# A change to a kernel

A Trainium2 kernel in raw Bass. Each change is traced through the code before it is run; then its result is given, and at the end why.

## The inputs

From the reference program:

~~~python
kernel_name = 'mk_flamingo_gated_d1_seqx_r4_5d6da5'
~~~

The reference program's inputs, by name, type and shape:

~~~text
x: float32 [4, 1024, 256]
ctx_1024: float32 [4, 154, 256]
g_xattn: float32 [1]
g_ffn: float32 [1]
L0_xattn_Wk: float32 [256, 256]
L0_xattn_Wv: float32 [256, 256]
L0_xattn_Wq: float32 [256, 256]
L0_xattn_Wo: float32 [256, 256]
L0_xattn_p_params: float32 [16, 9]
L0_ffn_gate_w: float32 [8, 256]
L0_ffn_correction_bias: float32 [8]
L0_ffn_Wg: float32 [8, 256, 128]
L0_ffn_Wu: float32 [8, 256, 128]
L0_ffn_Wd: float32 [8, 128, 256]
L0_ffn_Wg_s: float32 [256, 128]
L0_ffn_Wu_s: float32 [256, 128]
L0_ffn_Wd_s: float32 [128, 256]
~~~

## The kernel

This version passes the check below. Parts that the changes do not touch are left out, as marked.

~~~python
from contextlib import ExitStack
import concourse.bass as bass
import numpy as np
from concourse import mybir
F32 = mybir.dt.float32
F32R = mybir.dt.float32r
ALU = mybir.AluOpType
ACT = mybir.ActivationFunctionType
AX_X = mybir.AxisListType.X
P = 128
B, S, D = 4, 1024, 256
KL = 154
KPAD = 160
H, HD = 16, 16
DIST = 4
KM = P - DIST
K1 = KL - KM
E, I = 8, 128
NT = S // P
C = D // P
HALF = 512
NSTK = H // 2
PAIR = 2 * KL
NG = H // 4
# ... lines 25 to 29 left out
ROW = 64
KQ = 3 * HD
KS = KQ + 2
# ... lines 33 to 41 left out
def constants():
# ... lines 43 to 61 left out
    for name, n in (("lower4", 4), ("lower8", E)):
        a, b = np.divmod(np.arange(n * n)[None], n)
# ... lines 64 to 66 left out
def attention(nc, outer, ctx, x1, tg, t):
    def sb(name, shape, dt=F32, where=ctx):
        return where.enter_context(nc.sbuf_tensor(name, shape, dt))
    def sem(name):
        return outer.enter_context(nc.semaphore(name))
# ... lines 72 to 81 stand in the diff
    vb = sb("vb", [P, NG, 4, 32], where=outer)
    ex = sb("ex", [P, NEX, HALF], where=outer)
    raw = sb("raw", [P, NG, HALF], where=outer)
    dent = sb("dent", [P, H * HALF // P], where=outer)
    at = sb("at", [P, 2, HALF], where=outer)
# ... lines 87 to 89 left out
    xth, xtl = sb("xth", [P, C, HALF], F32R), sb("xtl", [P, C, HALF], F32R)
    qh, ql = sb("qh", [P, C, HALF], F32R), sb("ql", [P, C, HALF], F32R)
    kp = sb("kp", [P, C, KL])
    kh, kl = sb("kh", [P, C, KL], F32R), sb("kl", [P, C, KL], F32R)
    q_buf = {i: sb(f"qs{i}", [P, NSTK, HALF], F32R) for i in (0, 2)}
    d0 = [sb(f"d0{part}", [P, H, P], F32R) for part in ("h", "l")]
    d0s = [sb(f"d0s{part}", [P, H, 32], F32R) for part in ("h", "l")]
    d1 = [sb(f"d1{part}", [P, H, 32], F32R) for part in ("h", "l")]
# ... lines 98 to 108 left out
    idr = sb("idr", [P, P], F32R)
# ... lines 110 to 112 left out
    q_buf[1] = sb("qs1", [P, NSTK, HALF], F32R)
    k_buf = [sb(f"ks{i}", [P, NSTK, KL], F32R) for i in range(2)]
    k2 = sb("k2", [P, NSTK, P], F32R)
    vs = sb("vs", [P, D + 64])
    mx, nm = sb("mx", [P, TU, H]), sb("nm", [P, TU, 2 * H])
    mt = sb("mt", [2 * H, HALF], F32R)
    raw_first = sb("raw_first", [P, NG, HALF])
    raws = (raw_first, raw)
    wq = raw[:, 0, :].rearrange("p (c d) -> p c d", c=C)
    q_d = nc.dram_tensor("q_d", (NU, 2, P, C * HALF), F32).ap()
    k_d = nc.dram_tensor("k_d", (B, 2, P, C * KL), F32).ap()
# ... lines 124 to 134 stand in the diff
    xT_ps, xT_hi, work_free = sem("xT_ps"), sem("xT_hi"), sem("work_free")
    k_ps, kh_s, kl_s, v_ps = sem("k_ps"), sem("k_hi"), sem("k_lo"), sem("v_ps")
    q_ps, q_hi = sem("q_ps"), sem("q_hi")
    qd_out, kd_out = sem("q_stored"), sem("k_stored")
    qs_in, ks_in, ms_in = sem("qs_in"), sem("ks_in"), sem("ms_in")
    k2_s, v_s = sem("k2"), sem("v")
    sm_ps, mx_s = sem("scores_ps"), sem("mx")
    r_ps, relc_s, d_s = sem("rel_ps"), sem("relc"), sem("d")
    nmh_s, nm_s, mT_ps, mT_s = sem("nm_hi"), sem("nm"), sem("mT_ps"), sem("mT")
    st_ps, exp_s, pva_ps, pv_ps, raw_s = sem("sT_ps"), sem("exp"), sem("pva_ps"), sem("pv_ps"), sem("raw")
# ... lines 145 to 162 stand in the diff
        if u > 0:
            work_uses += [("y", u - 1, 0), ("y", u - 1, 1)]
    work_uses += [("y", NU - 1, 0), ("y", NU - 1, 1)]
    USE = {use: i for i, use in enumerate(work_uses)}
    def bank(*use):
        return W[USE[use] % 2]
    def freed(*use):
        return USE[use] + 1
# ... lines 171 to 173 left out
    def kept(u):
        return raws[u % 2]
    def qs(u):
        return q_buf[u % RQ]
# ... lines 178 to 184 stand in the diff
        eng.wait_ge(raw_s, NG * NU)
    def residual_done(eng):
        eng.wait_ge(work_free, len(work_uses))
    def sync(sp, load_weights):
        for dst, src in ((cst[:], t["cst"][:, 0:NKEPT]), (raw[:, 1, 0:P], t["cst"][:, NKEPT:NKEPT + P])):
            sp.dma_start(dst, src).then_inc(w_in, 16)
        sp.dma_start(x1[:, 0:TU, :], t["x"][0][:, 0:TU, :]).then_inc(x_first, 16)
        for dst, src in ((raw[:, 0, :], t["wq"].rearrange("p c d -> p (c d)")), (rel[:], t["rel"]), (gates[:], t["gates"])):
            sp.dma_start(dst, src).then_inc(w_in, 16)
        sp.dma_start(ctxb[:], t["ctx"][0]).then_inc(c_in, 16)
        sp.dma_start(wk[:], t["wk"]).then_inc(wk_in, 16)
        sp.dma_start(x1[:, TU:NT, :], t["x"][0][:, TU:NT, :]).then_inc(x_in[0], 16)
        sp.dma_start(wv[:], t["wv"]).then_inc(kv_in, 16)
        sp.dma_start(wo[:], t["wo"]).then_inc(kv_in, 16)
        def q_store(u, part):
            sp.dma_start(q_d[u, part], (qh, ql)[part][:].rearrange("p c n -> p (c n)").bitcast(F32)).then_inc(qd_out, 16)
# ... lines 201 to 239 stand in the diff
        def reciprocals_in(u):
# ... lines 241 to 304 stand in the diff
        def rstd_of(u):
            pool.wait_ge(mv_s, TU * (u + 1))
            nc.gpsimd.tensor_tensor(veps[:], mv[:, :, 1], con("eps"), ALU.add).then_inc(veps_s, 1)
            pool.wait_ge(veps_s, u + 1)
            if u > 0:
# ... lines 310 to 316 stand in the diff
        def values(b):
            pool.wait_ge(work_free, freed("v", b))
            if b > 0:
                pool.wait_ge(pv_ps, NG * 2 * b)
            nc.gpsimd.tensor_copy(va[:, :, 0:HD], vs[:, 0:D].rearrange("p (h d) -> p h d", h=H)).then_inc(v_s, 1)
            strip = con("strip").unsqueeze(1).unsqueeze(3).broadcast_to([P, NG, 4, HD])
            nc.gpsimd.tensor_tensor(vb[:, :, :, 0:HD], strip,
                                    vs[:, D:D + 64].rearrange("p (g d) -> p g d", g=NG).unsqueeze(2)
                                    .broadcast_to([P, NG, 4, HD]), ALU.mult).then_inc(v_s, 1)
        def rotated(b):
            n = 5 * b
            pool.wait_ge(relc_s, b + 1)
            shape = [P, 2 * H, 4, DIST]
            rot = con("rot").rearrange("p (r d) -> p r d", r=4).unsqueeze(1).broadcast_to(shape)
            nc.gpsimd.tensor_tensor(rotc[:], relc[:].unsqueeze(2).broadcast_to(shape), rot, ALU.mult).then_inc(rel_step, 1)
            pool.wait_ge(rel_step, n + 1)
            nc.gpsimd.tensor_tensor(rotc[:, :, :, 0:2], rotc[:, :, :, 0:2], rotc[:, :, :, 2:4], ALU.add).then_inc(rel_step, 1)
            pool.wait_ge(rel_step, n + 2)
            nc.gpsimd.tensor_tensor(relr[:], rotc[:, :, :, 0], rotc[:, :, :, 1], ALU.add).then_inc(rel_step, 1)
            pool.wait_ge(rel_step, n + 3)
            nc.gpsimd.tensor_copy(relr_h[:], relr[:]).then_inc(rel_step, 1)
            pool.wait_ge(rel_step, n + 4)
# ... lines 339 to 345 stand in the diff
                    part[:, tile * H:(tile + 1) * H, :].unsqueeze(2).broadcast_to([P, H, width // 4, 4]),
                    con(band).rearrange("p (a r) -> p a r", r=4).unsqueeze(1).broadcast_to([P, H, width // 4, 4]),
                    ALU.mult).then_inc(d_s, 1)
            def masked(out, causal, width):
                nc.gpsimd.tensor_tensor(out[:], out[:], con(causal).unsqueeze(1).broadcast_to([P, H, width]),
                                        ALU.add).then_inc(d_s, 1)
            pool.wait_ge(rel_step, 5 * b + 5)
            banded(d1[0], relr_h, 1, "band1", 32)
            pool.wait_ge(d_s, NDS * b + 1)
            masked(d1[0], "causal1", 32)
            banded(d1[1], relr_l, 1, "band1", 32)
            banded(d0[0], relr_h, 0, "band0", P)
            pool.wait_ge(d_s, NDS * b + 4)
            masked(d0[0], "causal0", P)
            banded(d0[1], relr_l, 0, "band0", P)
            pool.wait_ge(d_s, NDS * b + 6)
            for part in range(2):
                nc.gpsimd.tensor_copy(d0s[part][:, :, 0:DIST], d0[part][:, :, KM:P]).then_inc(d_s, 1)
        def unit(u):
            b = u // 2
            ahead = u < NU - 2
            if u % 2 == 0 and u > 0:
# ... lines 368 to 381 stand in the diff
        rstd_of(2)
        for u in range(NU):
            unit(u)
        return lambda: divide(NU - 2), lambda: divide(NU - 1)
    def scalar(act):
        act.wait_ge(w_in, 5 * 16)
        nc.scalar.activation(tg[:], gates[:], ACT.Tanh).then_inc(g_set, 1)
        nc.scalar.copy(idr[:], raw[:, 1, 0:P]).then_inc(const_set, 1)
# ... lines 390 to 393 left out
        def k_hi(b):
            act.wait_ge(work_free, freed("k", b))
            if b > 0:
                act.wait_ge(kd_out, 32 * b)
            nc.scalar.copy(kh[:], kp[:]).then_inc(kh_s, 1)
# ... lines 399 to 403 left out
                    act.wait_ge(r_ps, u // 2 + 1)
            nc.scalar.copy(qh[:, m, :], bank("q", u, m)[:]).then_inc(q_hi, 1)
        def short_chunk(b, a):
# ... lines 407 to 419 stand in the diff
                act.wait_ge(at_s, 2 * (u - 1))
            nc.scalar.copy(kept(u)[:, g, :], OT[:]).then_inc(raw_s, 1)
        def exponential(u, i):
            group = NG * u + i // 5
            n = NI * u + i
            short = i % 5 == 4
            if short and group > 0:
# ... lines 427 to 436 stand in the diff
                exponential(u, i)
                if i in (0, 1) and u % 2 == 0 and u > 0:
                    short_chunk(u // 2, i)
# ... lines 440 to 443 left out
                if ahead and i in X_HI:
                    x_hi(u + 2, X_HI.index(i))
                if ahead and i == K_HI and u % 2 == 0:
# ... lines 447 to 463 stand in the diff
    def vector(dve):
        dve.wait_ge(pool_set, 2)
        nc.vector.memset(va[:, :, HD:HD + 1], 1.0)
# ... lines 467 to 479 stand in the diff
            if u > 0:
                dve.wait_ge(veps_s, u)
                dve.wait_ge(xn_s, TU * u)
            for i in range(TU):
                nc.vector.bn_aggr(mv[:, i, :], stats[:, i, :]).then_inc(mv_s, 1)
        def normalised(u):
            dve.wait_ge(rstd_s, u + 1)
            if u > 0:
                dve.wait_ge(xT_ps, 2 * u)
            for i in range(TU):
                nc.vector.tensor_scalar(xn[:, i, :], x1[:, TU * u + i, :], mv[:, i, 0:1], rstd[:, i:i + 1],
                                        ALU.subtract, ALU.mult).then_inc(xn_s, 1)
        def x_lo(u, c):
            dve.wait_ge(xT_hi, 2 * u + c + 1)
            nc.vector.tensor_tensor(xtl[:, c, :], bank("x", u, c)[:], xth[:, c, :], ALU.subtract).then_inc(work_free, 1)
        def q_lo(u, m):
# ... lines 496 to 498 left out
            nc.vector.tensor_tensor(ql[:, m, :], bank("q", u, m)[:], qh[:, m, :], ALU.subtract).then_inc(work_free, 1)
        def k_in(b):
            dve.wait_ge(k_ps, b + 1)
            if b > 0:
                dve.wait_ge(kl_s, b)
            nc.vector.tensor_scalar(kp[:], bank("k", b)[:, 0:C * KL].rearrange("p (c k) -> p c k", c=C),
                                    rel[:, 2 * DIST:], None, ALU.add).then_inc(work_free, 1)
        def k_lo(b):
            dve.wait_ge(kh_s, b + 1)
            if b > 0:
                dve.wait_ge(kd_out, 32 * b)
            nc.vector.tensor_tensor(kl[:], kp[:], kh[:], ALU.subtract).then_inc(kl_s, 1)
        def rel_out(b):
            dve.wait_ge(r_ps, b + 1)
            if b > 0:
                dve.wait_ge(rel_step, 5 * (b - 1) + 1)
            for tile in range(2):
                done = nc.vector.tensor_copy(
                    relc[:, tile * H:(tile + 1) * H, :].rearrange("p (s a) d -> p a s d", a=2),
                    bank("r", b)[:, tile * ROW:(tile + 1) * ROW].rearrange("p (a s d) -> p a s d", a=2, s=NSTK))
                if tile == 1:
                    done.then_inc(relc_s, 1)
            dve.wait_ge(relc_s, b + 1)
            nc.vector.nop().then_inc(work_free, 1)
        def v_in(b):
            dve.wait_ge(v_ps, b + 1)
            if b > 0:
                dve.wait_ge(v_s, 2 * b)
            nc.vector.tensor_copy(vs[:], bank("v", b)[:, 0:D + 64]).then_inc(work_free, 1)
        def maximum(u, f):
# ... lines 529 to 553 stand in the diff
        def reciprocals(u):
            dve.wait_ge(den_in, 16 * (u + 1))
            nc.vector.reciprocal(dent[:], dent[:]).then_inc(rden_s, 1)
        def residual(u, pr):
            dve.wait_ge(y_ps, 2 * u + pr + 1)
            tile = TU * u + 2 * pr
            xs = x1[:, tile:tile + 2, :]
            nc.vector.scalar_tensor_tensor(xs, bank("y", u, pr)[:].rearrange("p (t d) -> p t d", t=2), tg[:, 0:1], xs,
                                           ALU.mult, ALU.add).then_inc(work_free, 1)
        def unit(u):
            ahead = u < NU - 2
# ... lines 565 to 572 stand in the diff
                    k_lo(u // 2 + 1)
                if ahead and i in X_LO:
                    x_lo(u + 2, X_LO.index(i))
                if ahead and i in Q_LO:
                    q_lo(u + 2, Q_LO.index(i))
                if i == RECIP and u > 0:
                    reciprocals(u - 1)
                if i == RV_OUT and ahead:
                    if u % 2:
                        v_in(u // 2 + 1)
                    else:
                        rel_out(u // 2 + 1)
                if u < NU - 3 and i in STATS:
                    tile_stats(u + 3, (2 * STATS.index(i), 2 * STATS.index(i) + 1))
                    if i == STATS[1]:
                        norm_stats(u + 3)
# ... lines 589 to 594 left out
        dve.wait_ge(x_first, 16)
# ... lines 596 to 599 left out
        nc.vector.scalar_tensor_tensor(wql[:], wq, SCALE, wqh[:], ALU.mult, ALU.subtract).then_inc(wq_set, 1)
        normalised(0)
# ... lines 602 to 604 left out
        nc.vector.tensor_tensor(relm[:], reld[:].unsqueeze(1).broadcast_to([P, 8, DIST]),
                                con("block").unsqueeze(2).broadcast_to([P, 8, DIST]), ALU.mult).then_inc(rel_set, 1)
        dve.wait_ge(rel_set, 2)
        nc.vector.tensor_copy(relh[:], relm[:]).then_inc(rel_set, 1)
        dve.wait_ge(rel_set, 3)
# ... lines 610 to 637 stand in the diff
        def residuals(u):
            for pr in range(2):
                residual(u, pr)
        return lambda: reciprocals(NU - 1), lambda: residuals(NU - 2), lambda: residuals(NU - 1)
    def tensor(pe):
        pe.wait_ge(const_set, 1)
        pe.wait_ge(wq_set, 2)
        ident = idr[:].bitcast(F32)
        def work(*use):
            if USE[use] > 1:
                pe.wait_ge(work_free, USE[use] - 1)
            return bank(*use)
        def transposes(u, c):
            w = work("x", u, c)
            pe.wait_ge(xn_s, TU * (u + 1))
            for j in range(TU):
                last_one = nc.tensor.transpose(w[:, j * P:(j + 1) * P], xn[:, j, c * P:(c + 1) * P], ident)
            last_one.then_inc(xT_ps, 1)
        def keys(b):
            pe.wait_ge(c_in, 16 * (b + 1))
            w = work("k", b)
            for m in range(2):
                for c in range(C):
                    last_one = nc.tensor.matmul(w[:, m * KL:(m + 1) * KL], wk[:, c, m * P:(m + 1) * P], ctxb[:, c, 0:KL],
                                                start=(c == 0), stop=(c == C - 1))
            last_one.then_inc(k_ps, 1)
        def values_in(b):
# ... lines 665 to 668 left out
            for j in range(4):
                for c in range(C):
                    last_one = nc.tensor.matmul(w[32 * j:32 * j + 32, D:D + 64], ctxb[:, c, KM:KM + 32],
                                                wv[:, c, :].rearrange("p (g j d) -> p g j d", g=NG, j=4)[:, :, j, :],
                                                start=(c == 0), stop=(c == C - 1))
            last_one.then_inc(v_ps, 1)
        def queries(u, m, pieces=range(C)):
            for c in pieces:
                if c == 0:
                    pe.wait_ge(work_free, freed("x", u, 1))
                    work("q", u, m)
                w = bank("q", u, m)
                for k, (wa, xa) in enumerate(((wql, xth), (wqh, xtl), (wqh, xth))):
                    last_one = nc.tensor.matmul(w[:], wa[:, c, m * P:(m + 1) * P], xa[:, c, :],
                                                start=(c == 0 and k == 0), stop=(c == C - 1 and k == 2))
                if c == C - 1:
                    last_one.then_inc(q_ps, 1)
        def relative(b):
            u = 2 * b
            pe.wait_ge(work_free, freed("q", u, 1))
            w = work("r", b)
            for tile in range(2):
                for m in range(2):
                    for k, (qa, ra) in enumerate(((ql, relh), (qh, rell), (qh, relh))):
                        col = tile * ROW + m * 8 * DIST
                        last_one = nc.tensor.matmul(w[:, col:col + 8 * DIST], qa[:, m, tile * P:(tile + 1) * P],
                                                    ra[:].rearrange("p s d -> p (s d)"), start=(k == 0), stop=(k == 2))
            last_one.then_inc(r_ps, 1)
        def fill(u, f):
            h, b = u % 2, u // 2
            tile, sp = fill_of(h, f)
# ... lines 700 to 728 stand in the diff
            for j in range(TU):
                last_one = nc.tensor.transpose(w[0:32, j * P:(j + 1) * P], nm[:, j, :], ident)
            last_one.then_inc(mT_ps, 1)
        def added(out, keys, q, corrections):
            for part in corrections:
# ... lines 734 to 762 stand in the diff
                                            start=(k == 0), stop=(k == 1))
            if h == 0:
                heads = slice(4 * g, 4 * g + 4)
                added(out, P, slice(KM, P), [part[:, heads, :] for part in d0s])
                last_one = added(out, P, slice(P, 2 * P), [part[:, heads, :] for part in d1])
            last_one.then_inc(st_ps, 1)
        def values(u, g, short):
            n = NI * u + 5 * g
            pe.wait_ge(exp_s, n + 4 + short)
            if not short:
                if u > 0 or g > 0:
# ... lines 774 to 780 stand in the diff
                last_one.then_inc(pva_ps, 1)
            else:
                q0 = KM if u % 2 == 0 else 0
                nc.tensor.matmul(OT[:, q0:HALF], vb[:, g, :, :].rearrange("p j d -> p (j d)"),
                                 ex[:, (n + 4) % NEX, q0:HALF], start=False, stop=True, skip_group_check=True)\
                    .then_inc(pv_ps, 1)
        def project(u, pr):
            pe.wait_ge(at_s, 2 * (u + 1))
            if u == 0 and pr == 0:
                pe.wait_ge(kv_in, 2 * 16)
            w = work("y", u, pr)
            for k in range(2):
                j = 2 * pr + k
                for g in range(2):
                    last_one = nc.tensor.matmul(w[:, k * D:(k + 1) * D], at[:, g, j * P:(j + 1) * P], wo[:, g, :],
                                                start=(g == 0), stop=(g == 1))
            last_one.then_inc(y_ps, 1)
        def unit(u):
# ... lines 799 to 818 stand in the diff
                    if u % 2:
                        values_in(b + 1)
                    else:
                        relative(b + 1)
                if i == NFILL + 1 and u < NU - 1:
                    max_T(u + 1)
                if i in (18, 19) and 0 < u < NU - 1:
# ... lines 826 to 835 stand in the diff
            transposes(1, c)
        pe.wait_ge(kv_in, 2 * 16)
        values_in(0)
        for m in range(2):
            queries(1, m)
        for f in range(NFILL):
            fill(0, f)
# ... lines 843 to 852 left out
def experts(nc, ctx, x1, tg, t, out, attend):
    (attend_sync, attend_gpsimd, attend_scalar, attend_vector, attend_tensor, scores_done, exp_done, raw_done,
     residual_done) = attend
    def sb(name, shape, dt=F32):
        return ctx.enter_context(nc.sbuf_tensor(name, shape, dt))
    def sem(name):
        return ctx.enter_context(nc.semaphore(name))
# ... lines 860 to 877 left out
    rows = sb("rows", [32 + E, HALF])
# ... lines 879 to 891 left out
    R = 3
    sg = sb("sg", [P, R, HALF])
    hh, hl = sb("hh", [P, R, HALF], F32R), sb("hl", [P, R, HALF], F32R)
    def bank(name):
        return ctx.enter_context(nc.psum_tensor(name, [P, HALF], F32))
# ... lines 897 to 899 left out
    PU = [bank("pu0"), bank("pu1")]
    w_in, c_in = [sem(f"wx_in{e}") for e in range(NE1)], sem("const_in")
    w_hi, w_lo, gst_s, tab_s = sem("wx_hi"), sem("wx_lo"), sem("router_set"), sem("tables_set")
    stat_s, mv_s, veps_s, rstd_s, xn_s = sem("stat_b"), sem("mv_b"), sem("veps_b"), sem("rstd_b"), sem("xn_b")
    t_ps, t_hi, misc_free = sem("xT_ps_b"), sem("xT_hi_b"), sem("misc_free")
    gl_ps, lgT_s, lg_ps, sc_s = sem("router_ps"), sem("router_out"), sem("logits_ps"), sem("scores_set")
    route, ct_ps = sem("route_step"), sem("cwT_ps")
# ... lines 907 to 913 left out
    RG = 2
# ... lines 915 to 954 left out
    def _(pool):
# ... lines 956 to 960 left out
        def rstd_of(n):
            pool.wait_ge(mv_s, TB * (n + 1))
            nc.gpsimd.tensor_tensor(veps[:], mv[:, :, 1], con("eps"), ALU.add).then_inc(veps_s, 1)
            pool.wait_ge(veps_s, n + 1)
            nc.gpsimd.tensor_tensor(rstd[:], veps[:], con("mhalf"), ALU.pow).then_inc(rstd_s, 1)
# ... lines 966 to 1028 left out
    def _(dve):
# ... lines 1030 to 1041 left out
        def norm_stats(n):
            for i in range(TB):
                nc.vector.bn_stats(stats[:, i, :], x1[:, n * TB + i, :]).then_inc(stat_s, 1)
            dve.wait_ge(stat_s, TB * (n + 1))
            dve.nop().then_inc(waited, 1)
            for i in range(TB):
                nc.vector.bn_aggr(mv[:, i, :], stats[:, i, :]).then_inc(mv_s, 1)
        def normalised(n):
            dve.wait_ge(rstd_s, n + 1)
            dve.wait_ge(t_ps, 2 * n)
            for i in range(TB):
                nc.vector.tensor_scalar(xn[:, i, :], x1[:, n * TB + i, :], mv[:, i, 0:1], rstd[:, i:i + 1],
                                        ALU.subtract, ALU.mult).then_inc(xn_s, 1)
        def x_lo(n, slot, chunks=range(C)):
            for c in chunks:
                dve.wait_ge(t_hi, 2 * n + c + 1)
                nc.vector.tensor_tensor(xl[:, slot, c, :], PM[:], xh[:, slot, c, :], ALU.subtract).then_inc(misc_free, 1)
# ... lines 1059 to 1062 left out
        def routing(n, part):
            at = [0 if part == 0 else 8]
# ... lines 1065 to 1106 left out
        def product(k, i):
# ... lines 1108 to 1110 left out
            done = nc.vector.tensor_tensor(sg[:, i % R, :], PU[i % RG][:], sg[:, i % R, :], ALU.mult)
# ... lines 1112 to 1169 left out
    def _(pe):
# ... lines 1171 to 1178 left out
        def transposes(n, chunks=range(C)):
            for c in chunks:
                pe.wait_ge(misc_free, 4 * n + c + 1)
                if c == 0:
                    pe.wait_ge(xn_s, TB * (n + 1))
                for j in range(TB):
                    last = nc.tensor.transpose(PM[:, j * P:(j + 1) * P], xn[:, j, c * P:(c + 1) * P], ident)
                last.then_inc(t_ps, 1)
# ... lines 1187 to 1219 left out
        def down(k, i):
# ... lines 1221 to 1225 left out
            for j in range(TB):
                q = slice(j * P, (j + 1) * P)
                y = PY[j // 2][:, (j % 2) * D:(j % 2 + 1) * D]
                for s, (ha, wa) in enumerate(split3((hh, hl), (wxh, wxl))):
                    last = nc.tensor.matmul(y, ha[:, i % R, q], wa[:, e, 2 * C * I:XW],
                                            start=(e == 0 and s == 0 and j % 2 == 0), stop=(e == NE1 - 1 and s == 2),
                                            skip_group_check=True)
# ... lines 1233 to 1261 left out
def program(nc, t, out):
    with ExitStack() as outer:
        x1 = outer.enter_context(nc.sbuf_tensor("x1", [P, B * NT, D], F32))
# ... lines 1265 to 1268 left out
def kernel(x, ctx_1024, g_xattn, g_ffn, L0_xattn_Wk, L0_xattn_Wv, L0_xattn_Wq, L0_xattn_Wo, L0_xattn_p_params,
# ... lines 1270 to 1273 left out
    def rows(w):
# ... lines 1275 to 1282 left out
    for at, many, one in ((0, L0_ffn_Wg, L0_ffn_Wg_s), (C * I, L0_ffn_Wu, L0_ffn_Wu_s)):
# ... lines 1284 to 1310 left out
~~~

## The check

Each version is built for the chip and then run in the instruction-level simulator with its race detector on. The run must end, and the outputs must be finite and agree with the reference within bounds. A version can fail by a data race, a semaphore race, a deadlock, NaN or inf, wrong values, a read of memory that it has not written, or a refusal by the build. The simulator fills memory that was never written with NaN and refuses most reads of bytes that still belong to an earlier tile.

## Change 1, to the kernel above

~~~diff
--- before.py
+++ after.py
@@ -72,10 +72,10 @@
     TU = NT // 2
     NU = 2 * B
     NI = 20
-    NEV = 3 * NG
     NFILL = TU * NSTK // 2
     NEX = 9
     RQ = 3
+    RM = 3
     gates = sb("gates", [P, 2], where=outer)
     wo = sb("wo", [P, 2, D], where=outer)
     va = sb("va", [P, H, 32], where=outer)
@@ -124,11 +124,11 @@
     den_d = nc.dram_tensor("den_d", (4, NG * HALF), F32).ap()
     rden_d = nc.dram_tensor("rden_d", (4, NG * HALF), F32).ap()
     W = [ctx.enter_context(nc.psum_tensor(f"work{i}", [P, HALF], F32)) for i in range(2)]
-    SM = ctx.enter_context(nc.psum_tensor("smax", [P, 2, HALF], F32))
-    ST = ctx.enter_context(nc.psum_tensor("sT", [P, 3, HALF], F32))
+    SM = ctx.enter_context(nc.psum_tensor("smax", [P, 3, HALF], F32))
+    ST = ctx.enter_context(nc.psum_tensor("sT", [P, 2, HALF], F32))
     OT = ctx.enter_context(nc.psum_tensor("oT", [P, HALF], F32))
     x_in, w_in, c_in = [sem(f"x_in{i}") for i in range(B)], sem("w_in"), sem("ctx_in")
-    wk_in, kv_in, x_first, fill_in = sem("wk_in"), sem("wv_wo_in"), sem("x_first_half_in"), sem("fill_in")
+    wk_in, kv_in, x_first, zero_s = sem("wk_in"), sem("wv_wo_in"), sem("x_first_half_in"), sem("q_zeroed")
     const_set, pool_set, wq_set, rel_set = sem("const_set"), sem("pool_set"), sem("wq_set"), sem("rel_set")
     rel_step, g_set = sem("rel_step"), sem("g_set")
     stat_s, mv_s, veps_s, rstd_s, xn_s = sem("stat"), sem("mv"), sem("veps"), sem("rstd"), sem("xn")
@@ -145,18 +145,20 @@
     shift_in, den_out, den_in, rden_s, rden_out, rden_in = sem("shift_in"), sem("den_out"), sem("den_in"), sem("rden"), sem("rden_out"), sem("rden_in")
     at_s, y_ps = sem("at"), sem("y_ps")
     NDS = 8
-    XN_AT, X_PE, X_HI, X_LO = 0, (1, 2), (2, 3), (3, 4)
-    K_PE, K_IN, K_HI, K_LO = 0, 1, 2, 3
+    XN_AT, X_PE, X_HI, X_LO = 15, 1, (1, 2), (2, 3)
+    K_PE, K_IN, K_HI, K_LO = 2, 3, 4, 5
     Q_PE, Q_HI, Q_LO = (4, 5, 6, 7), (6, 8), (7, 9)
-    RV_PE, RV_OUT, RECIP, STATS = 10, 11, 9, (13, 14)
-    work_uses = [("x", 0, 0), ("x", 0, 1), ("q", 0, 0), ("q", 0, 1), ("k", 0), ("r", 0), ("x", 1, 0), ("x", 1, 1),
+    RV_PE, RV_OUT, RECIP, STATS = 11, 12, 10, (12, 13)
+    work_uses = [("x", 0, 0), ("x", 0, 1), ("k", 0), ("q", 0, 0), ("q", 0, 1), ("r", 0), ("x", 1, 0), ("x", 1, 1),
                  ("v", 0), ("q", 1, 0), ("q", 1, 1), ("m", 0)]
     for u in range(NU):
         ahead = u < NU - 2
+        if ahead:
+            work_uses += [("x", u + 2, 0), ("x", u + 2, 1)]
         if ahead and u % 2 == 0:
             work_uses.append(("k", u // 2 + 1))
         if ahead:
-            work_uses += [("x", u + 2, 0), ("x", u + 2, 1), ("q", u + 2, 0), ("q", u + 2, 1)]
+            work_uses += [("q", u + 2, 0), ("q", u + 2, 1)]
             work_uses.append(("v", u // 2 + 1) if u % 2 else ("r", u // 2 + 1))
         if u < NU - 1:
             work_uses.append(("m", u + 1))
@@ -178,7 +180,7 @@
     def ks(b):
         return k_buf[b % 2]
     def scores_done(eng):
-        eng.wait_ge(st_ps, NEV * NU)
+        eng.wait_ge(st_ps, NI * NU)
     def exp_done(eng):
         eng.wait_ge(exp_s, NI * NU)
     def raw_done(eng):
@@ -201,39 +203,36 @@
         def q_stack(u):
             sp.wait_ge(qd_out, 32 * (u + 1))
             if u > 2:
-                sp.wait_ge(st_ps, NEV * (u - 2))
+                sp.wait_ge(st_ps, NI * (u - 2))
+            elif u > 0:
+                sp.wait_ge(zero_s, u)
             for r in range(3):
                 rows = q_d[u, r % 2].rearrange("(s d) (a n) -> a d s n", d=HD, a=2)
                 for a in range(2):
                     at_row = ROW * a + HD * r
                     sp.dma_start(qs(u)[at_row:at_row + HD, :, :].bitcast(F32), rows[a]).then_inc(qs_in, 16)
-        def k_stack(b):
+        def k_store(b):
             sp.wait_ge(kh_s, b + 1)
             sp.dma_start(k_d[b, 0], kh[:].rearrange("p c k -> p (c k)").bitcast(F32)).then_inc(kd_out, 16)
             sp.wait_ge(kl_s, b + 1)
             sp.dma_start(k_d[b, 1], kl[:].rearrange("p c k -> p (c k)").bitcast(F32)).then_inc(kd_out, 16)
+        def k_stack(b):
             sp.wait_ge(kd_out, 32 * (b + 1))
             if b > 1:
-                sp.wait_ge(st_ps, NEV * 2 * (b - 1))
+                sp.wait_ge(st_ps, NI * 2 * (b - 1))
             for r in range(3):
                 rows = k_d[b, r // 2].rearrange("(s d) (a k) -> a d s k", d=HD, a=2)
                 for a in range(2):
                     at_row = ROW * a + HD * r
                     sp.dma_start(ks(b)[at_row:at_row + HD, :, :].bitcast(F32), rows[a]).then_inc(ks_in, 16)
-        def m_stack(u):
-            sp.wait_ge(mT_s, u + 1)
-            for a in range(2):
-                for part in range(2):
-                    at_row = ROW * a + KQ + part
-                    sp.dma_start(qs(u)[at_row:at_row + 1, :, :].bitcast(F32),
-                                 mt[H * part + a:H * (part + 1):2, :].bitcast(F32)).then_inc(ms_in, 16)
         def divisors_out(u):
             sp.wait_ge(raw_s, NG * (u + 1))
             sp.dma_start(den_d.rearrange("j (g n) -> j g n", g=NG), kept(u)[HD::32, :, :]).then_inc(den_out, 16)
+            for j in range(4):
+                sp.dma_start(kept(u)[32 * j + HD:32 * j + 32, 0:2, :], kept(u)[32 * j:32 * j + HD, 2:4, :]).then_inc(shift_in, 16)
+        def divisors_in(u):
             sp.wait_ge(den_out, 16 * (u + 1))
             sp.dma_start(dent[:], den_d.rearrange("j (p n) -> (j p) n", p=32)).then_inc(den_in, 16)
-            for j in range(4):
-                sp.dma_start(kept(u)[32 * j + HD:32 * j + 32, 0:2, :], kept(u)[32 * j:32 * j + HD, 2:4, :]).then_inc(shift_in, 16)
         def reciprocals_out(u):
             sp.wait_ge(rden_s, u + 1)
             sp.dma_start(rden_d.rearrange("j (p n) -> (j p) n", p=32), dent[:]).then_inc(rden_out, 16)
@@ -241,64 +240,67 @@
             sp.wait_ge(rden_out, 16 * (u + 1))
             if u > 0:
                 sp.wait_ge(y_ps, 2 * u)
-            sp.dma_start(at[:].rearrange("p g n -> p (g n)"),
-                         rden_d.rearrange("j (k n) -> j k n", k=2).unsqueeze(2).broadcast_to([4, 2, HD, 2 * HALF]))\
-                .then_inc(rden_in, 16)
+            for j in range(4):
+                for k in range(2):
+                    sp.dma_start(at[32 * j + HD * k:32 * j + HD * (k + 1), :, :].rearrange("p g n -> p (g n)"),
+                                 rden_d[j:j + 1, 2 * k * HALF:2 * (k + 1) * HALF].broadcast_to([HD, 2 * HALF]))\
+                        .then_inc(rden_in, 16)
         def unit(u):
             ahead = u < NU - 2
             if ahead and u % 2 == 0:
+                k_store(u // 2 + 1)
+            if u > 0:
+                divisors_out(u - 1)
+            if ahead and u % 2 == 0:
                 k_stack(u // 2 + 1)
             if u > 0:
-                divisors_out(u - 1)
-                reciprocals_out(u - 1)
+                divisors_in(u - 1)
             if ahead:
                 sp.wait_ge(q_hi, 2 * (u + 3))
                 q_store(u + 2, 0)
+                sp.wait_ge(work_free, freed("q", u + 2, 1))
+                q_store(u + 2, 1)
+            if u > 0:
+                reciprocals_out(u - 1)
+            if ahead:
+                q_stack(u + 2)
             if u > 0:
                 reciprocals_in(u - 1)
-            if ahead:
-                sp.wait_ge(work_free, freed("q", u + 2, 1))
-                q_store(u + 2, 1)
-                q_stack(u + 2)
             if u % 2 and u < NU - 3:
                 sp.wait_ge(v_ps, u // 2 + 2)
                 sp.dma_start(ctxb[:], t["ctx"][u // 2 + 2]).then_inc(c_in, 16)
-            if u < NU - 1:
-                m_stack(u + 1)
             if u == NU - 2:
                 sp.wait_ge(qs_in, 6 * 16 * NU)
                 load_weights()
+        sp.wait_ge(x_in[0], 16)
+        sp.dma_start(x1[:, NT:2 * NT, :], t["x"][1]).then_inc(x_in[1], 16)
+        k_store(0)
         sp.wait_ge(q_hi, 2)
         q_store(0, 0)
         sp.wait_ge(work_free, freed("q", 0, 1))
         q_store(0, 1)
+        sp.wait_ge(pool_set, 7)
+        k_stack(0)
         q_stack(0)
-        sp.wait_ge(pool_set, 6)
-        k_stack(0)
-        zeros = k2[0:ROW - KS, :, :].rearrange("p s k -> p (s k)").bitcast(F32)
-        for i in range(RQ):
-            for a in range(2):
-                sp.dma_start(q_buf[i][ROW * a + KS:ROW * (a + 1), :, :].rearrange("p s n -> p (s n)").bitcast(F32)
-                             .rearrange("p (r k) -> p r k", r=4),
-                             zeros.unsqueeze(1).broadcast_to([ROW - KS, 4, NSTK * P])).then_inc(fill_in, 16)
-        for i in range(1, B):
-            sp.dma_start(x1[:, i * NT:(i + 1) * NT, :], t["x"][i]).then_inc(x_in[i], 16)
         sp.wait_ge(v_ps, 1)
         sp.dma_start(ctxb[:], t["ctx"][1]).then_inc(c_in, 16)
         sp.wait_ge(work_free, freed("q", 1, 1))
         q_store(1, 0)
         q_store(1, 1)
         q_stack(1)
-        m_stack(0)
+        for i in range(2, B):
+            sp.dma_start(x1[:, i * NT:(i + 1) * NT, :], t["x"][i]).then_inc(x_in[i], 16)
         for u in range(NU):
             unit(u)
         divisors_out(NU - 1)
+        divisors_in(NU - 1)
         reciprocals_out(NU - 1)
         reciprocals_in(NU - 1)
     def gpsimd(pool):
         nc.gpsimd.memset(va[:], 0.0).then_inc(pool_set, 1)
         nc.gpsimd.memset(vb[:], 0.0).then_inc(pool_set, 1)
         nc.gpsimd.memset(k2[:].bitcast(F32), 0.0).then_inc(pool_set, 1)
+        nc.gpsimd.memset(q_buf[0][:].bitcast(F32), 0.0).then_inc(pool_set, 1)
         for part, rest in zip(d0s, (NEG, 0.0)):
             nc.gpsimd.memset(part[:].bitcast(F32), rest).then_inc(pool_set, 1)
         pool.wait_ge(w_in, 5 * 16)
@@ -310,7 +312,7 @@
                 pool.wait_ge(xn_s, TU * u)
             nc.gpsimd.tensor_tensor(rstd[:], veps[:], con("mhalf"), ALU.pow).then_inc(rstd_s, 1)
         def divide(u):
-            pool.wait_ge(rden_in, 16 * (u + 1))
+            pool.wait_ge(rden_in, 128 * (u + 1))
             pool.wait_ge(shift_in, 64 * (u + 1))
             for g in range(2):
                 nc.gpsimd.tensor_tensor(at[:, g, :], kept(u)[:, g, :], at[:, g, :], ALU.mult).then_inc(at_s, 1)
@@ -339,7 +341,7 @@
             nc.gpsimd.tensor_tensor(relr_l[:], relr[:], relr_h[:], ALU.subtract).then_inc(rel_step, 1)
         def near(b):
             if b > 0:
-                pool.wait_ge(st_ps, NEV * (2 * b - 1))
+                pool.wait_ge(st_ps, NI * (2 * b - 1))
             def banded(out, part, tile, band, width):
                 nc.gpsimd.tensor_tensor(
                     out[:].rearrange("p h (a r) -> p h a r", r=4),
@@ -368,14 +370,18 @@
                 values(b)
             if u % 2 and ahead:
                 near(b + 1)
+            if u < NU - 3:
+                rstd_of(u + 3)
             if 0 < u < NU - 1:
                 divide(u - 1)
             if u % 2 == 0 and ahead:
                 rotated(b + 1)
-            if u < NU - 3:
-                rstd_of(u + 3)
+        def zeroed(i):
+            nc.gpsimd.memset(q_buf[i][:].bitcast(F32), 0.0).then_inc(zero_s, 1)
         rstd_of(0)
+        zeroed(1)
         rstd_of(1)
+        zeroed(2)
         rotated(0)
         near(0)
         values(0)
@@ -407,13 +413,20 @@
             rows = slice(ROW * a, ROW * a + KS)
             if a == 0:
                 act.wait_ge(ks_in, 6 * 16 * (b + 1))
+                act.wait_ge(pool_set, 7)
                 if b > 0:
-                    act.wait_ge(st_ps, NEV * 2 * b)
-                else:
-                    act.wait_ge(fill_in, 2 * RQ * 16)
+                    act.wait_ge(st_ps, NI * 2 * b)
             for par in range(2):
                 q = 32 * (2 * par + a)
                 nc.scalar.copy(k2[rows, par::2, q:q + K1], ks(b)[rows, par::2, KM:KL]).then_inc(k2_s, 1)
+        def m_stack(u):
+            act.wait_ge(mT_s, u + 1)
+            if u > 2:
+                act.wait_ge(st_ps, NI * (u - 2))
+            for a in range(2):
+                at_row = ROW * a + KQ
+                act.dma_start(qs(u)[at_row:at_row + 2, :, :].bitcast(F32), mt[H * a:H * (a + 1), :].bitcast(F32))\
+                    .then_inc(ms_in, 16)
         def raw_out(u, g):
             act.wait_ge(pv_ps, NG * u + g + 1)
             if u > 1:
@@ -427,10 +440,10 @@
                 act.wait_ge(pva_ps, group)
             elif i % 5 == 0 and group > 1:
                 act.wait_ge(pv_ps, group - 1)
-            act.wait_ge(st_ps, 3 * group + i % 5 // 2 + 1)
+            act.wait_ge(st_ps, n + 1)
             rows = P if short else KM
             q0 = KM if u % 2 == 0 and short else 0
-            nc.scalar.activation(ex[0:rows, n % NEX, q0:HALF], ST[0:rows, n % 3, q0:HALF], ACT.Exp).then_inc(exp_s, 1)
+            nc.scalar.activation(ex[0:rows, n % NEX, q0:HALF], ST[0:rows, n % 2, q0:HALF], ACT.Exp).then_inc(exp_s, 1)
         def unit(u):
             ahead = u < NU - 2
             for i in range(NI):
@@ -447,17 +460,20 @@
                     k_hi(u // 2 + 1)
                 if ahead and i in Q_HI:
                     q_out(u + 2, Q_HI.index(i))
+                if i == NFILL + 2 and u < NU - 1:
+                    m_stack(u + 1)
         for c in range(C):
             x_hi(0, c)
+        k_hi(0)
         for m in range(2):
             q_out(0, m)
-        k_hi(0)
         for c in range(C):
             x_hi(1, c)
         for m in range(2):
             q_out(1, m)
         for a in range(2):
             short_chunk(0, a)
+        m_stack(0)
         for u in range(NU):
             unit(u)
         return lambda: raw_out(NU - 1, 3)
@@ -467,13 +483,14 @@
         for j in range(4):
             last_one = nc.vector.memset(vb[32 * j:32 * j + K1, :, j, HD:HD + 1], 1.0)
         for buf in k_buf:
-            for a in range(2):
-                last_one = nc.vector.memset(buf[ROW * a + 32:ROW * (a + 1), :, :].bitcast(F32), 1.0)
+            last_one = nc.vector.memset(buf[:].bitcast(F32), 1.0)
         last_one.then_inc(pool_set, 1)
         def tile_stats(u, tiles=range(TU)):
             for i in tiles:
                 if i == 0 and u > 0:
                     dve.wait_ge(mv_s, TU * u)
+                    if u % 2 == 0:
+                        dve.wait_ge(x_in[u // 2], 16)
                 nc.vector.bn_stats(stats[:, i, :], x1[:, TU * u + i, :]).then_inc(stat_s, 1)
         def norm_stats(u):
             dve.wait_ge(stat_s, TU * (u + 1))
@@ -529,25 +546,29 @@
             h = u % 2
             tile, sp = fill_of(h, f)
             keys = P if h == 0 and tile == 0 else KL
-            dve.wait_ge(sm_ps, NFILL * u + f + 1)
-            if f == 0 and u > 0:
-                dve.wait_ge(nm_s, u)
-            nc.vector.reduce_max(mx[:, tile, 4 * sp:4 * sp + 4].rearrange("p (s a) -> p a s", a=2),
-                                 SM[:, :, 0:PAIR].rearrange("p a (s k) -> p a s k", s=2)[:, :, :, 0:keys],
-                                 AX_X).then_inc(mx_s, 1)
+            for a in range(2):
+                n = 2 * (NFILL * u + f) + a
+                dve.wait_ge(sm_ps, n + 1)
+                if f == 0 and a == 0 and u > 0:
+                    dve.wait_ge(nm_s, u)
+                nc.vector.reduce_max(mx[:, tile, a * NSTK + 2 * sp:a * NSTK + 2 * sp + 2],
+                                     SM[:, n % RM, 0:PAIR].rearrange("p (s k) -> p s k", s=2)[:, :, 0:keys],
+                                     AX_X).then_inc(mx_s, 1)
         def minus_max(u):
-            dve.wait_ge(mx_s, NFILL * (u + 1))
+            dve.wait_ge(mx_s, 2 * NFILL * (u + 1))
             if u > 0:
                 dve.wait_ge(mT_ps, u)
-            nc.vector.scalar_tensor_tensor(nm[:, :, 0:H].bitcast(F32R), mx[:], -2.0, mx[:], ALU.mult, ALU.add)\
+            parts = nm[:].rearrange("p t (a r s) -> p t a r s", a=2, r=2)
+            largest = mx[:].rearrange("p t (a s) -> p t a s", a=2)
+            nc.vector.scalar_tensor_tensor(parts[:, :, :, 0, :].bitcast(F32R), largest, -2.0, largest, ALU.mult, ALU.add)\
                 .then_inc(nmh_s, 1)
             dve.wait_ge(nmh_s, u + 1)
-            nc.vector.scalar_tensor_tensor(nm[:, :, H:2 * H], mx[:], -1.0, nm[:, :, 0:H],
+            nc.vector.scalar_tensor_tensor(parts[:, :, :, 1, :], largest, -1.0, parts[:, :, :, 0, :],
                                            ALU.mult, ALU.subtract).then_inc(nm_s, 1)
         def max_out(u):
             dve.wait_ge(mT_ps, u + 1)
             if u > 0:
-                dve.wait_ge(ms_in, 64 * u)
+                dve.wait_ge(ms_in, 32 * u)
             nc.vector.tensor_copy(mt[:], bank("m", u)[0:32, :]).then_inc(mT_s, 1)
             dve.wait_ge(mT_s, u + 1)
             nc.vector.nop().then_inc(work_free, 1)
@@ -565,8 +586,8 @@
             for i in range(NI):
                 if u < NU - 1 and i < NFILL:
                     maximum(u + 1, i)
-                if ahead and i == XN_AT:
-                    normalised(u + 2)
+                if u < NU - 3 and i == XN_AT:
+                    normalised(u + 3)
                 if ahead and i == K_IN and u % 2 == 0:
                     k_in(u // 2 + 1)
                 if ahead and i == K_LO and u % 2 == 0:
@@ -610,28 +631,28 @@
         nc.vector.tensor_tensor(rell[:], relm[:], relh[:], ALU.subtract).then_inc(rel_set, 1)
         for c in range(C):
             x_lo(0, c)
+        k_in(0)
         dve.wait_ge(x_in[0], 16)
         tile_stats(1)
         norm_stats(1)
+        k_lo(0)
         for m in range(2):
             q_lo(0, m)
-        k_in(0)
+        rel_out(0)
         normalised(1)
-        k_lo(0)
-        rel_out(0)
         for c in range(C):
             x_lo(1, c)
         v_in(0)
         for m in range(2):
             q_lo(1, m)
-        for i in range(1, B):
-            dve.wait_ge(x_in[i], 16)
-        tile_stats(2)
-        norm_stats(2)
         for f in range(NFILL):
             maximum(0, f)
+            if f in (5, 7):
+                tile_stats(2, (f - 5, f - 4))
         minus_max(0)
         max_out(0)
+        norm_stats(2)
+        normalised(2)
         dve.wait_ge(g_set, 1)
         for u in range(NU):
             unit(u)
@@ -700,29 +721,31 @@
             if f == 0:
                 pe.wait_ge(qs_in, 6 * 16 * (u + 1))
                 pe.wait_ge(ks_in, 6 * 16 * (b + 1))
-            if u > 0 or f > 0:
-                pe.wait_ge(mx_s, NFILL * u + f)
+            n = 2 * (NFILL * u + f)
+            if n > 1:
+                pe.wait_ge(mx_s, n - 1)
             edge = tile if h == 0 else 2
             keys = P if edge == 0 else KL
-            for s in (2 * sp, 2 * sp + 1):
+            if edge < 2 and f % 4 == 0:
+                pe.wait_ge(d_s, NDS * b + (NDS if edge == 0 else 3))
+            out = [SM[:, (n + a) % RM, 0:PAIR].rearrange("p (s k) -> p s k", s=2) for a in range(2)]
+            for s in range(2):
                 for a in range(2):
                     rows = slice(ROW * a, ROW * a + KQ)
-                    last_one = nc.tensor.matmul(SM[:, a, s % 2 * KL:s % 2 * KL + keys], qs(u)[rows, s, tile * P:(tile + 1) * P],
-                                                ks(b)[rows, s, 0:keys], start=True, stop=True)
-            if edge < 2:
-                if f % 4 == 0:
-                    pe.wait_ge(d_s, NDS * b + (NDS if edge == 0 else 3))
-                for a in range(2):
-                    both = SM[:, a, 0:PAIR].rearrange("p (s k) -> p s k", s=2)
-                    heads = slice(4 * sp + a, 4 * sp + 4, 2)
-                    for part in range(2):
-                        if edge == 0:
-                            last_one = nc.tensor.matmul(both[:, :, 0:P], idr[:], d0[part][:, heads, :], start=False, stop=True,
-                                                        skip_group_check=True)
-                        else:
-                            last_one = nc.tensor.matmul(both[:, :, KM:KL], idr[:], d1[part][:, heads, 0:K1], start=False,
-                                                        stop=True, skip_group_check=True)
-            last_one.then_inc(sm_ps, 1)
+                    done = nc.tensor.matmul(out[a][:, s, 0:keys], qs(u)[rows, 2 * sp + s, tile * P:(tile + 1) * P],
+                                            ks(b)[rows, 2 * sp + s, 0:keys], start=True, stop=True)
+                    if s == 1 and edge == 2:
+                        done.then_inc(sm_ps, 1)
+            for a in range(2) if edge < 2 else ():
+                heads = slice(4 * sp + a, 4 * sp + 4, 2)
+                for part in range(2):
+                    if edge == 0:
+                        done = nc.tensor.matmul(out[a][:, :, 0:P], idr[:], d0[part][:, heads, :], start=False, stop=True,
+                                                skip_group_check=True)
+                    else:
+                        done = nc.tensor.matmul(out[a][:, :, KM:KL], idr[:], d1[part][:, heads, 0:K1], start=False,
+                                                stop=True, skip_group_check=True)
+                done.then_inc(sm_ps, 1)
         def max_T(u):
             w = work("m", u)
             pe.wait_ge(nm_s, u + 1)
@@ -734,29 +757,27 @@
                 last = nc.tensor.matmul(out[0:keys, q], part, idr[:, q.start % P:(q.stop - 1) % P + 1], start=False,
                                         stop=True, skip_group_check=True)
             return last
-        def score_pair(u, s):
-            n = NI * u + 5 * (s // 2) + 2 * (s % 2)
+        def score_head(u, i):
+            n = NI * u + i
+            g, j = divmod(i, 5)
             h, b = u % 2, u // 2
             if n > 1:
                 pe.wait_ge(exp_s, n - 1)
-            if s == 0:
-                pe.wait_ge(ms_in, 64 * (u + 1))
-                pe.wait_ge(fill_in, 2 * RQ * 16)
-            for a in range(2):
-                rows = slice(ROW * a, ROW * a + KS)
-                last_one = nc.tensor.matmul(ST[0:KM, (n + a) % 3, :], ks(b)[rows, s, 0:KM], qs(u)[rows, s, :],
-                                            start=True, stop=True)
+            if i == 0:
+                pe.wait_ge(ms_in, 32 * (u + 1))
+            s, a = divmod(4 * g + j, 2)
+            rows = slice(ROW * a, ROW * a + KS)
+            last_one = nc.tensor.matmul(ST[0:KM, n % 2, :], ks(b)[rows, s, 0:KM], qs(u)[rows, s, :], start=True, stop=True)
             if h == 0:
-                for a in range(2):
-                    last_one = added(ST[:, (n + a) % 3, :], KM, slice(0, P), [part[:, 2 * s + a, 0:KM] for part in d0])
+                last_one = added(ST[:, n % 2, :], KM, slice(0, P), [part[:, 4 * g + j, 0:KM] for part in d0])
             last_one.then_inc(st_ps, 1)
         def score_short(u, g):
             n = NI * u + 5 * g + 4
             h, b = u % 2, u // 2
-            pe.wait_ge(exp_s, n - 2)
+            pe.wait_ge(exp_s, n - 1)
             if h == 0 and g == 0:
                 pe.wait_ge(k2_s, 4 * (b + 1))
-            out = ST[:, n % 3, :]
+            out = ST[:, n % 2, :]
             q0 = KM if h == 0 else 0
             for k in range(2):
                 last_one = nc.tensor.matmul(out[:, q0:HALF], k2[:, 2 * g + k, :], qs(u)[:, 2 * g + k, q0:HALF],
@@ -774,7 +795,7 @@
                     pe.wait_ge(raw_s, NG * u + g)
                 if u % 2 == 0 and g == 0:
                     pe.wait_ge(v_s, 2 * (u // 2 + 1))
-                    pe.wait_ge(pool_set, 6)
+                    pe.wait_ge(pool_set, 7)
                 for j in range(4):
                     last_one = nc.tensor.matmul(OT[32 * j:32 * j + 32, :], va[0:KM, 4 * g + j, :],
                                                 ex[0:KM, (n + j) % NEX, :], start=True, stop=True)
@@ -799,20 +820,24 @@
             b = u // 2
             ahead = u < NU - 2
             for i in range(NI):
-                if i % 5 in (0, 2):
-                    score_pair(u, 2 * (i // 5) + i % 5 // 2)
-                elif i % 5 == 4:
+                if i == 0 and u < NU - 1:
+                    fill(u + 1, 0)
+                    if ahead:
+                        transposes(u + 2, 0)
+                if i % 5 < 4:
+                    score_head(u, i)
+                else:
                     score_short(u, i // 5)
                 if i in (1, 3) and u > 0:
                     values(u - 1, NG - 1, i // 2)
                 if i > 5 and i % 5 in (1, 3):
                     values(u, i // 5 - 1, i % 5 // 2)
-                if u < NU - 1 and i < NFILL:
+                if u < NU - 1 and 0 < i < NFILL:
                     fill(u + 1, i)
                 if ahead and i == K_PE and u % 2 == 0:
                     keys(b + 1)
-                if ahead and i in X_PE:
-                    transposes(u + 2, X_PE.index(i))
+                if ahead and i == X_PE:
+                    transposes(u + 2, 1)
                 if ahead and i in Q_PE:
                     queries(u + 2, Q_PE.index(i) // 2, (Q_PE.index(i) % 2,))
                 if ahead and i == RV_PE:
@@ -826,10 +851,10 @@
                     project(u - 1, i - 18)
         for c in range(C):
             transposes(0, c)
+        pe.wait_ge(wk_in, 16)
+        keys(0)
         for m in range(2):
             queries(0, m)
-        pe.wait_ge(wk_in, 16)
-        keys(0)
         pe.wait_ge(rel_set, 4)
         relative(0)
         for c in range(C):
~~~

### Trace

1. The hunks, in the diff's order:
- Constants: `NEV` goes, `RM = 3` comes.
- PSUM: `SM` goes from 2 to 3 banks and `ST` from 3 to 2. The total stays 2+3+2+1 = 8. `fill_in` becomes `zero_s`.
- Schedule: `XN_AT`, `X_*`, `K_*`, `RV_*`, `STATS` and the order of `work_uses` change.
- `st_ps` counts become `NI` per unit.
- SP: `k_store` is split off, `divisors_out` now holds the shift DMAs, `divisors_in` is new, and `reciprocals_in` becomes 8 DMAs. The order of `unit` and of the prologue changes.
- GpSimd: `q_buf` memsets, the `rden_in` count, and `rstd_of` before `divide`.
- ScalarE: `m_stack` with 2 DMAs, `ST` slot `n % 2`, `k_hi(0)` earlier.
- VectorE: `k_buf` memset, per-half maxima, new order of `nm` columns, `normalised(u + 3)`, prologue order.
- PE: `fill` by `SM[:, (n + a) % RM]`, `score_head`, new places for `transposes` and `keys`.

2. Does `pool_set` reach 7? GpSimd adds `va`, `vb`, `k2`, `q_buf[0]` and two `d0s`, which is 6. VectorE adds one after the `k_buf` memsets. That is 7, so the waits can be met. `q_stack(1)` waits `zero_s` 1 and `q_stack(2)` waits 2, which cover the memsets of `q_buf[1]` and `q_buf[2]`. `q_buf[0]` is covered by the SP's wait for 7.

3. Do the three `SM` banks hold? For f = 0, n = 0 writes banks 0 and 1 without a wait. For f = 1, n = 2 writes banks 2 and 0, and waits `mx_s` 1, so maximum 0 has left bank 0. For f = 2, n = 4 writes banks 1 and 2 and waits 3, so maxima 0 to 2 are done. The last fill of unit 0 has n = 30 and waits 29, which covers maxima 0 to 28, and the old tenants are 27 and 28. `sm_ps` rises once per half in both branches. This closes.

4. Do the two `ST` banks hold? `score_head` n waits `exp_s` n - 1, so exponential n - 2, the old tenant of bank n % 2, is done. `score_short` uses the same count. One `st_ps` step per i gives 20 per unit, which matches `NI`. Neighbouring heads of one group use different row groups but different banks, and from one group to the next, where they share a bank, the `exp_s` wait shows the earlier matmul done, so the row-tile rule is kept.

5. The max rows. `nm` columns are a, r, s, so `mt[H * a:H * (a + 1)]` holds 2 parts of 8 stacks. That matches destination rows KQ and KQ + 1 with 8 stacks of 512. Two DMAs give 32, as `ms_in` expects. For u > 2, `st_ps >= NI * (u - 2)` frees `qs(u)` of unit u - 3.

6. `divisors_out`. The first DMA reads `kept(u)[HD::32, :, :]`, partitions 16, 48, 80 and 112, all four groups. The next lines at once issue DMAs that write `kept(u)[32 * j + HD:32 * j + 32, 0:2, :]`. For j = 0 that is partitions 16 to 31, groups 0 and 1, so partition 16 is in both. Before the change, `sp.wait_ge(den_out, 16 * (u + 1))` stood between them; it now stands in `divisors_in`, after the shifts.
Does the shared SP queue order them? The Trainium skill's DMA page says that an earlier descriptor has finished reading when a later one completes only within one queue of one SDMA engine, and that nothing orders DMAs across the 16 engines. A 4-partition source runs on at most 4 engines, while a 16-partition copy may use 16. So the shift can overwrite the denominators of groups 0 and 1 while they are being read. No printed wait separates them.

7. Work banks in an even unit, taking u = 0. `work_uses` now continues after `("m", 0)`, index 11, with x(2,0) = 12, x(2,1) = 13, k(1) = 14, q(2,0) = 15. The banks are 0, 1, 0, 1. On PE the order is transposes at i = 0 and i = 1, `keys` at i = 2, `queries` at i = 4, which agrees with the list.
On VectorE, `X_LO = (2, 3)` and `K_IN = 3`. In the loop body the line `if ahead and i == K_IN` comes before `if ahead and i in X_LO`. So the frees come as x_lo(2,0) at i = 2, then `k_in(1)` at i = 3, then x_lo(2,1) at i = 3. The list has x(2,1) before k(1).

8. Can that swap pass a wait too soon? After x_lo(2,0), `work_free` is 13. `keys(1)` needs USE - 1 = 13, so it proceeds into bank 0, and `k_in(1)` lifts the count to 14. `queries(2, 0)` waits `freed("x", 2, 1)` = 14, and `work("q", 2, 0)` waits 15 - 1 = 14. Both are met by the increment of `k_in`, with x_lo(2,1) still to run. The query matmul then writes bank 1, which x_lo(2,1) reads through `bank("x", 2, 1)`.

9. Does another wait on PE cover it? Before `queries` at i = 4 stands `fill(1, 4)`, n = 2 * (16 + 4) = 40, which waits `mx_s` 39. That is maximum index 38, namely f = 3, a = 0 of unit 1. VectorE issues that at i = 3 ahead of `k_in` and `x_lo`. `score_short` waits only for exponentials. Nothing holds `queries` behind x_lo(2,1). Bank 1 may thus be written by PE while VectorE reads it, which the Trainium skill's PSUM page calls a collision. In the old schedule `K_IN` = 1 preceded both `X_LO` places and the list had k first.

10. The prologue: `x_lo(0, c)`, `k_in(0)`, `q_lo`, `rel_out` follows x, x, k, q, q, r. It is in order. Odd units have no k. The swap recurs at u = 2 and u = 4.

11. `reciprocals_in`: 8 DMAs of 16 partitions by 1024 cover `at`, and the count 128 per unit matches `divide`. No trouble there.

12. Weighing. Counts, slots and shapes mostly close, and no cycle of waits shows. Two unordered pairs remain: the query matmul against x_lo(2,1) in work bank 1, and the shift DMAs against the denominators' read. The first is met already in unit 0, and both are overlapping accesses without an order. A data race is the forecast.

Verdict before the run: it fails with a data race (chance of passing: 6 in 100).

### Result

The version deadlocked.

~~~text
DeadlockException: Deadlock detected!
simulate(): machine quiescent with 34 timeline(s) still parked — deadlock:
  core 0 I-104: parked on SemWait { wait: SyncWait { sync_type: semaphore, id: 125, ant_name: Some("k_hi"), wait_mode: sem_ge_imm, wait_value: Some(2), wait_reg: None }, receive_overhead_ns: 0 }
  core 0 I-1999: parked on SemWait { wait: SyncWait { sync_type: semaphore, id: 137, ant_name: Some("scores_ps"), wait_mode: sem_ge_imm, wait_value: Some(9), wait_reg: None }, receive_overhead_ns: 7 }
  core 0 I-3718: parked on SemWait { wait: SyncWait { sync_type: semaphore, id: 138, ant_name: Some("mx"), wait_mode: sem_ge_imm, wait_value: Some(9), wait_reg: None }, receive_overhead_ns: 29 }
[cut]
~~~

## Trying a fix

The printed part of the message shows `scores_ps`, which is `sm_ps`, wanted at 9 by `maximum(0, 4)` with a = 0, and `mx` wanted at 9 by `fill(0, 5)`, where n = 10. The first four fills gave `sm_ps` 8, and the fifth gave nothing. In an even unit `edge = tile`, and the four tiles make it 0 to 3. Edges 0 and 1 step `sm_ps` in the correction loop. The new line `if s == 1 and edge == 2:` steps it only for 2, so tile 3 never signals; `fill_of` is left out, but f = 4 likely starts that tile. VectorE then waits for PE and PE for VectorE. The wait for `k_hi` 2 on SP follows, since ScalarE likely stands at `mT_s` in `m_stack(0)`. The rest of the list is cut. A repair must signal each half without corrections once, at its last matmul. Only this test decides it; no other printed place has it.

~~~diff
--- before.py
+++ after.py
@@ -735,5 +735,5 @@
                     done = nc.tensor.matmul(out[a][:, s, 0:keys], qs(u)[rows, 2 * sp + s, tile * P:(tile + 1) * P],
                                             ks(b)[rows, 2 * sp + s, 0:keys], start=True, stop=True)
-                    if s == 1 and edge == 2:
+                    if s == 1 and edge >= 2:
                         done.then_inc(sm_ps, 1)
             for a in range(2) if edge < 2 else ():
~~~

Every edge now steps `sm_ps` twice per fill, 32 per unit, as `maximum` and the three banks expect, so the prologue's wait cycle should open. The patch adds no storage and no wait. It lets the run reach unit 0 and later units, where steps 6 and 8 of the trace found two unordered pairs: the shift DMAs against the denominators' read, and the queries against `x_lo(2, 1)`. Either may now show as a data race, and that outweighs the rest. Chance of passing: 25 in 100.

The patched version failed with a data race.

~~~text
PsumBankConflict: PSUM bank conflict (core 0): PE WRITE(work1) and the earlier Activation READ(work1) both use PSUM bank 1, partitions 0-31, and nothing orders them: the earlier instruction is Activation instruction #23 and engine PE is only synchronized with Activation instructions through #22. Two engines may not access one 2048-byte PSUM bank within the same 32-partition quadrant at the same time, reads included and whether or not their bytes overlap (here partitions 0-127 on Activation and 0-127 on PE): the bank is one single-ported RAM per partition and the hardware does not arbitrate. On trn2 the NEFF runs to completion and NRT reports TRAINIUM_NC_ERROR_TYPE_PSUM_COLLISION (NRT_EXEC_COMPLETED_WITH_ERR, code 1004), a colliding read can return corrupted data and a colliding Activation or DVE write is mostly dropped; measured for every pairing of a PE write, an Activation read or write and a DVE read or write in one block, clean across quadrants and across banks. Order the two with a semaphore wait, or put them on different banks. (neuron-cc's scheduler fences such pairs, in a pas
~~~

### A second try, on top of the first

The deadlock is gone, and a race that it hid now shows. The printed part, cut at its end, names a PE write of `work1` against Activation #23, with PE synchronized through #22. At i = 4 `score_short` waits `exp_s` 3, the exponential of i = 2; the next ScalarE instruction is `x_hi(2, 1)`, likely #23, reading bank 1. `queries(2, 0)` wants `work_free` 14, meant for `x_lo(2, 1)`, which itself waits for that read. In the VectorE loop `k_in(1)` stands first at i = 3 and supplies the 14, as step 8 of the trace found. `K_IN = 3` beside `X_LO = (2, 3)` set it off. The increments must follow `work_uses`, so `k_in` moves behind `x_lo` and the schedule numbers stay. The other lost order, step 6, gets its `den_out` wait back before the shifts.

~~~diff
--- before.py
+++ after.py
@@ -230,7 +230,8 @@
             sp.dma_start(den_d.rearrange("j (g n) -> j g n", g=NG), kept(u)[HD::32, :, :]).then_inc(den_out, 16)
             for j in range(4):
+                if j == 0:
+                    sp.wait_ge(den_out, 16 * (u + 1))
                 sp.dma_start(kept(u)[32 * j + HD:32 * j + 32, 0:2, :], kept(u)[32 * j:32 * j + HD, 2:4, :]).then_inc(shift_in, 16)
         def divisors_in(u):
-            sp.wait_ge(den_out, 16 * (u + 1))
             sp.dma_start(dent[:], den_d.rearrange("j (p n) -> (j p) n", p=32)).then_inc(den_in, 16)
         def reciprocals_out(u):
@@ -589,10 +590,10 @@
                 if u < NU - 3 and i == XN_AT:
                     normalised(u + 3)
+                if ahead and i in X_LO:
+                    x_lo(u + 2, X_LO.index(i))
                 if ahead and i == K_IN and u % 2 == 0:
                     k_in(u // 2 + 1)
                 if ahead and i == K_LO and u % 2 == 0:
                     k_lo(u // 2 + 1)
-                if ahead and i in X_LO:
-                    x_lo(u + 2, X_LO.index(i))
                 if ahead and i in Q_LO:
                     q_lo(u + 2, Q_LO.index(i))
~~~

The count of 14 now comes from `x_lo(2, 1)`, which itself follows ScalarE's read, and `k_in(1)` gives 15; units 2 and 4 follow the same order. `x_lo(2, 1)` needs only transposes that PE issues before `keys(1)`, so no cycle of waits appears. The `den_out` wait follows its own DMA and cannot block. No total changes. What remains is a later race in units that no run has reached, or a slip in a left-out line; a pass is somewhat likelier than not. Chance of passing: 66 in 100.

The patched version passed the check.

The pass confirms both cures: even units signal every half, and `k_in` no longer supplies the count meant for `x_lo`. The `den_out` wait was tested by no run alone, and the patched version was not run on a chip. It gives up issuing `k_stack` before that wait. `K_IN = 4` would also mend the order. "needs only transposes" is false: `x_lo` also waits `xT_hi`, ScalarE's. #23 rested on left-out lines.

## Why change 1 failed

A wait can pass only if the paths that its producers take give the increments that it counts; the code decides this. In the earlier kernel `last_one.then_inc(sm_ps, 1)` was unconditional, so edge 3 was harmless. A chip would hang too; the Trainium skill's page on debugging hangs lists unsatisfiable semaphore waits as a cause.

The second fault has another rule: a shared count says how many frees have happened, not which. `freed` is right by itself only while the frees come in the order of `work_uses`. The old schedule kept that order with `K_IN` = 1 before both `X_LO` places and k first in the list.

The trace in hindsight. Step 3 failed at "`sm_ps` rises once per half in both branches". It took `edge` to be 0, 1 or 2 and never ran `edge = tile if h == 0 else 2` for tile 3. The shape `mx = [P, TU, H]` with TU = 4, the index `mx[:, tile, ...]` and the increment moved from an unconditional line to the tests `edge == 2` and `edge < 2` would have shown that eight increments per even unit are missing, whatever order `fill_of` gives. Step 12's "no cycle of waits shows" rests on that error. Step 9's "`score_short` waits only for exponentials" is false too: for h == 0 and g == 0 it also waits `k2_s`. That wait does not order `queries` behind `x_lo(2, 1)`, so the step's conclusion stands.

The ranking in step 12 is wrong as well: the fills of unit 0 run in the prologue, before either suspected race can be met. With the deadlock gone, the swap of steps 7 to 9 did show as a bank conflict, but against ScalarE's read of the bank, which step 8 does not name. The shift DMAs of step 6 were reported by no run; that finding rests on the code and the DMA page. The patched version has neither. The bank and slot counts of steps 3 and 4 recount correctly.

To carry over. When an unconditional semaphore increment is moved into branches, run the branch variable through every value it can take, and check that each one reaches exactly the number of increments that the waiter counts. Where several uses share one count, check also that their increments come in the order that the waits assume, or that another wait gives the missing order.
